# A change to a kernel

A Trainium2 kernel in raw Bass. Each change is traced through the code before it is run; then its result is given, and at the end why.

## The inputs

From the reference program:

~~~python
kernel_name = 'mk_cond_resid_d4_seqx_r4_9c0c0f'
~~~

The reference program's inputs, by name, type and shape:

~~~text
x: float32 [32, 64, 512]
itok_B_1_198: int32 [32]
itok_B_0_3: int32 [32]
itok_B_0_6: int32 [32]
itok_Bx257_0_4111: int32 [32, 257]
itok_B_37_3939: int32 [32]
L0_cond_weights: float32 [200, 64, 64]
L1_cond_W_base: float32 [512, 512]
L1_cond_Wt: float32 [512, 512]
L1_cond_A: float32 [4, 16, 512]
L1_cond_B_w: float32 [4, 512, 16]
L1_cond_Wp: float32 [512, 512]
L1_cond_scaling: float32 [4]
L2_cond_W: float32 [512, 512]
L2_cond_A: float32 [8, 16, 512]
L2_cond_Bm: float32 [8, 512, 16]
L2_cond_scalings: float32 [8]
L3_cond_Wq: float32 [512, 512]
L3_cond_Wk: float32 [256, 512]
L3_cond_Wv: float32 [256, 512]
L3_cond_Wo: float32 [512, 512]
L3_cond_q_norm_scale: float32 [64]
L3_cond_k_norm_scale: float32 [64]
L3_cond_k_blocks: float32 [4112, 4, 16, 64]
L3_cond_v_blocks: float32 [4112, 4, 16, 64]
~~~

## The kernel

This version passes the check below. Parts that the changes do not touch are left out, as marked.

~~~python
from contextlib import ExitStack
import numpy as np
# ... lines 3 to 8 stand in the diff
ACT = mybir.ActivationFunctionType
AX = mybir.AxisListType
NB, T, D, HD = 32, 64, 512, 64
NPAIR = 16
NG = 4
NBLK = 257
KVROWS = 4112 * 16
RO = 4
RQ = 3
RS, RP, RT = 3, 4, 3
LT, LV, LO, LF = 3, 5, 10, 11
# ... lines 20 to 49 left out
    def done(self, ins, s, *key):
        n = 1 if s in ("pe", "act", "dve", "pool") else 16
        self.count[s] = self.count.get(s, 0) + n
        ins.then_inc(self._sem(s), n)
        assert key not in self.new, key
        self.new[key] = (s, self.count[s])
    def need(self, eng, who, *key):
        s, v = self.known.get(key, ("pe", 0)) if self.known is not None else ("pe", 0)
        if self.known and key not in self.known:
            raise KeyError(key)
        if self.seen.get((who, s), 0) < v:
            self.seen[(who, s)] = v
            eng.wait_ge(self._sem(s), v)
class Ring:
    def __init__(self, banks):
        self.banks, self.n, self.readers, self.where = banks, 0, [()] * len(banks), {}
    def take(self, need, key, readers):
        i = self.n % len(self.banks)
        self.n += 1
        for r in self.readers[i]:
            need(*r)
        self.readers[i] = readers
        self.where[key] = self.banks[i]
        return self.banks[i]
def program(nc, book, X, W0, WB, WT, AT, BT, WP, W2, A2, V2D, WQKV, WO, KV, TBL, CFD, CID, FSD, SCR, out):
    ctx = ExitStack()
    with ctx:
        book.start(nc, ctx)
        def sb(name, shape, dt=F32):
            return ctx.enter_context(nc.sbuf_tensor(name, shape, dt))
        psum = [ctx.enter_context(nc.psum_tensor(f"ps{i}", [128, 512], F32)) for i in range(8)]
# ... lines 81 to 89 left out
        def f(name, p0=0, p1=128):
            a, b = FS[name]
# ... lines 92 to 121 stand in the diff
        t2 = sb("t2", [128, 512])
# ... lines 123 to 133 stand in the diff
        rs = sb("rs", [128, 128])
# ... lines 135 to 165 stand in the diff
        kvf = small[:, 0:1]
        rf = small[:, 1:2]
# ... lines 168 to 180 left out
        ringA = Ring(psum)
        ringS = Ring(psum[0:3])
        ringT = Ring(psum[3:6])
        ringO = Ring([psum[6]])
        ringF = Ring([psum[7]])
# ... lines 186 to 189 left out
        def _(pe):
            def need(*key):
                book.need(pe, "pe", *key)
# ... lines 193 to 203 stand in the diff
                        ins = mm(ps[:, p * 128:(p + 1) * 128], xs[:, p, fc * 128:(fc + 1) * 128], w0[:, G % 2, p, :],
                                 start=True, stop=True)
                    done(ins, "x1", G, fc)
            def factors():
# ... lines 208 to 217 left out
                ps = ringA.take(need, ("v1",), [("v1c",)])
                for j in range(4):
                    ins = mm(ps[0:64, :], bt[:, j, :], wp[:, j, :], start=(j == 0), stop=(j == 3))
# ... lines 221 to 249 stand in the diff
                ps = ringT.take(need, ("qt", p), [("qtc", p)])
                for gp in range(2):
# ... lines 252 to 271 left out
            def index_kill():
                need("CA")
                need("CB")
                need("vA")
                need("vB")
                ps = ringA.take(need, ("kill",), [("VA",), ("VB",)])
                mm(ps[:, 0:16], CA[:, 0:128], vA, start=True, stop=False)
                mm(ps[:, 0:16], CB[:, 0:128], vB, start=False, stop=True)
                mm(ps[0:32, 16:32], CA[:, 128:160], vA, start=True, stop=False)
                ins = mm(ps[0:32, 16:32], CB[:, 128:160], vB, start=False, stop=True)
                done(ins, "kill")
            def index_win():
# ... lines 284 to 286 left out
                for i in range(21):
                    mm(ps[0:32, i * 16:(i + 1) * 16], MA[:, i * 32:(i + 1) * 32], VA, start=True, stop=False)
                    ins = mm(ps[0:32, i * 16:(i + 1) * 16], MB[:, i * 32:(i + 1) * 32], VB[:, :], start=False, stop=True)
                done(ins, "win")
# ... lines 291 to 330 stand in the diff
                    need("old", b, c_)
                    need("patch", b, c_)
                need("new", p)
                for gp in range(2):
                    ps = ringT.take(need, ("kt", b, gp), [("ktc", b, gp)])
                    for c_ in range(2):
                        tr(ps[:, c_ * 128:(c_ + 1) * 128], KVo[:, p % RO, h * 2 + c_, gp * 128:(gp + 1) * 128], ident)
                    hs = slice(h * 64, h * 64 + 64)
                    ins = tr(ps[:, 256:320], KVn[hs, p % 4, gp * 128:(gp + 1) * 128], c("ident", h * 64, h * 64 + 64)[:, hs])
                    done(ins, "kt", b, gp)
            def scores(n):
                b, g = HEADS[n]
                p, h, gp, g2 = b // 2, b % 2, g // 2, g % 2
# ... lines 344 to 351 stand in the diff
                need("exp", n)
                ps = ringT.take(need, ("pt", n), [("ptc", n)])
# ... lines 354 to 372 left out
            def turn_out(b):
                need("oc", b)
                ps = ringT.take(need, ("ot", b), [("otc", b)])
                for gp in range(2):
# ... lines 377 to 383 stand in the diff
                       start=(k == 0), stop=False, skip_group_check=True)
# ... lines 385 to 402 stand in the diff
                if n % 8 == 0 and 2 <= n // 8 + 1 < NPAIR:
                    qt(n // 8 + 1)
                if n % 4 == 1 and n // 4 + 1 < NB:
# ... lines 406 to 417 left out
        def _(act):
            def need(*key):
                book.need(act, "act", *key)
            def done(ins, *key):
# ... lines 422 to 450 stand in the diff
                        need("ld", "n", p - 2)
                    done(nc.scalar.copy(nt[:, p % 2, 256:512], ringA.where[("kv", p)][:, 256:512]), "kvv", p)
# ... lines 453 to 457 left out
            def qsquare(p):
                need("q", p)
# ... lines 460 to 466 stand in the diff
            def qtc(p):
                need("qt", p)
                need("qzero")
                if p >= RQ:
# ... lines 471 to 497 stand in the diff
                    need("sp", n)
                    need("pzero")
                    if n >= RP:
# ... lines 501 to 504 left out
                if 0 <= m < 128 and m % 2 == 0:
                    need("pt", m)
# ... lines 507 to 512 stand in the diff
                    if p >= 2:
                        need("ld", "out", p - 2)
                    done(nc.scalar.copy(Fo[:, p % 2, :], ringF.where[("f", p)][:, :]), "fc", p)
        @block.vector
        def _(dve):
            def need(*key):
                book.need(dve, "dve", *key)
            def done(ins, *key):
# ... lines 521 to 526 stand in the diff
            need("ld", "ci")
            done(v.tensor_scalar(w0i[:, :], cint("cond"), 64, None, ALU.mult), "w0i0")
            step(v.tensor_scalar(ti[:, 0:1], cint("kvw"), 4, None, ALU.arith_shift_right), "ti0")
            done(v.tensor_scalar(ti[:, 1:2], cint("kvw"), 15, None, ALU.bitwise_and), "ti1")
            done(v.tensor_tensor(w0i[:, :], w0i[:, :], cint("c").to_broadcast([128, 16]), ALU.add), "w0i")
# ... lines 532 to 538 stand in the diff
            step(v.tensor_copy(rf, ti[:, 1:2]), "rf")
            step(v.tensor_scalar(oh, c("iota16", 0, 32), rf[0:32, :], None, ALU.is_equal), "oh")
# ... lines 541 to 544 left out
            def blockdiag(G):
                need("ld", "stage", G)
                if G >= 2:
                    need("x1", G - 2, 3)
# ... lines 549 to 555 stand in the diff
            ang = t1[:, :].rearrange("p (a d) -> p a d", a=16)
            kvt = small[:, 2:18]
            kvg = t2[:, 0:16]
# ... lines 559 to 564 left out
            for i, (dst, off) in enumerate(((sq[:, :], 0.0), (yy[:, :], 0.25))):
# ... lines 566 to 570 left out
                step(v.scalar_tensor_tensor(dst, n_, -C3, m_, ALU.mult, ALU.add), "rr", i, 5)
                if off:
                    step(v.tensor_scalar(dst, dst, float(np.pi / 2), None, ALU.add), "rr", i, 6)
# ... lines 574 to 586 stand in the diff
                                        c("iota16", 0, 32).unsqueeze(1).to_broadcast([32, 21, 16]), ALU.mult, ALU.add), "r336")
            done(v.tensor_tensor(E, blkf.unsqueeze(2).to_broadcast([32, 21, 32]),
                                 c("ident", 0, 32)[:, 0:32].unsqueeze(1).to_broadcast([32, 21, 32]), ALU.mult), "E")
            step(v.tensor_scalar(rows, r336[:, 0:256], oh[:, 0:1], None, ALU.mult), "rows", 0)
# ... lines 591 to 620 stand in the diff
                done(v.tensor_copy(bwB, ringA.where[("bw",)][0:32, 8:9]), "bwc")
                need("bwc")
                book.new[("bwd",)] = book.new[("bwc",)]
                a, b_ = ringA.where[("spA",)], ringA.where[("spB",)]
# ... lines 625 to 630 left out
            def survive():
                need("kill")
                ps = ringA.where[("kill",)]
                for nm, P, o, t_, v_, g_, V in (("A", 128, 0, tA, vA, gA, VA), ("B", 32, 16, tB, vB, gB, VB[:, :])):
                    step(v.tensor_scalar(t_, ps[0:P, o:o + 16], 0.0, None, ALU.is_equal), "alive", nm)
                    step(v.tensor_tensor(t_, t_, v_, ALU.mult), "alive2", nm)
                    done(v.tensor_tensor(V, t_, g_, ALU.mult), "V" + nm)
            def winners():
                need("win")
                step(v.tensor_copy(w336, ringA.where[("win",)][0:32, 0:336]), "w336")
                step(v.tensor_scalar(win, w336[:, 0:320], oh[:, 0:1], None, ALU.mult), "winner", 0)
                for k in range(1, 16):
                    w = min(320, 336 - k)
                    step(v.scalar_tensor_tensor(win[:, 0:w], w336[:, k:k + w], oh[:, k:k + 1], win[:, 0:w], ALU.mult,
                                                ALU.add), "winner", k)
# ... lines 646 to 653 stand in the diff
                done(v.tensor_copy(inw[64:128, :], pr[:, 1, :]), "inwd")
            def zc(G, s, z, mk, M):
# ... lines 656 to 681 stand in the diff
                    need(k0 + "y", p)
                    v.tensor_tensor(t1[:, 0:w].rearrange("p (h a d) -> p h a d", a=2, d=32), y,
                                    a.unsqueeze(1).to_broadcast([128, nh, 2, 32]), ALU.mult)
# ... lines 685 to 689 left out
                if 3 in parts:
                    need(k0 + "sum", p)
                    if k0 == "q" and p >= 2:
                        need("qt", p - 2)
# ... lines 694 to 760 stand in the diff
                    b = n // 4
                    need("s", n)
# ... lines 763 to 775 left out
                if 0 <= m < 128 and m % 4 == 3:
# ... lines 777 to 782 left out
                    done(v.tensor_tensor(Os[:, b % 2, :].rearrange("p (g d) -> p g d", g=4),
                                         ringO.where[("o", b)][:, 0:256].rearrange("p (g d) -> p g d", g=4),
# ... lines 785 to 797 stand in the diff
            def need(*key):
                book.need(pool, "pool", *key)
            off = bass.IndirectOffsetOnAxis
# ... lines 801 to 807 stand in the diff
                if G == 0:
                    need("ti")
# ... lines 810 to 812 left out
            def old(p):
                if p >= RO:
                    need("pv", 8 * (p - RO) + 7)
                for h in range(2):
                    for c_ in range(2):
                        b = 2 * p + h
                        ins = nc.gpsimd.indirect_dma_start(KVo[:, p % RO, h * 2 + c_, :], None, KV[:, :],
# ... lines 820 to 831 stand in the diff
                need("ld", "n", p)
# ... lines 833 to 846 left out
        def _(sp):
            def need(*key):
                book.need(sp, "sp", *key)
            def load(dst, src, *key):
                book.done(nc.sync.dma_start(dst, src), "d_" + "_".join(map(str, key)), "ld", *key)
# ... lines 852 to 855 left out
            load(xs, X[:, 0, :, :], "x", 0)
            load(wt, WT[:, :, :], "wt")
# ... lines 858 to 868 stand in the diff
                    load(xs, X[:, G + 1, :, :], "x", G + 1)
                for p in range(4 * G, 4 * G + 4):
# ... lines 871 to 878 stand in the diff
            for p in PAIRS:
                need("ld", "out", p)
# ... lines 881 to 908 left out
def _layout(i):
    a = {k: np.asarray(v) for k, v in i.items()}
    cf, cc = _constants()
    cond, i1, i2, kv = (a[k].astype(np.int32) for k in ("itok_B_1_198", "itok_B_0_3", "itok_B_0_6", "itok_B_37_3939"))
# ... lines 913 to 917 left out
        return np.repeat(v.reshape(16, 2).T, 64, axis=0)
# ... lines 919 to 938 left out
    wo = a["L3_cond_Wo"].T.reshape(2, 2, 2, 64, 512).transpose(0, 2, 1, 3, 4).reshape(512, 512)
# ... lines 940 to 981 left out
~~~

## The check

Each version is built for the chip and then run in the instruction-level simulator with its race detector on. The run must end, and the outputs must be finite and agree with the reference within bounds. A version can fail by a data race, a semaphore race, a deadlock, NaN or inf, wrong values, a read of memory that it has not written, or a refusal by the build. The simulator fills memory that was never written with NaN and refuses most reads of bytes that still belong to an earlier tile.

## Change 1, to the kernel above

~~~diff
--- before.py
+++ after.py
@@ -3,6 +3,8 @@
 import concourse.bass as bass
 from concourse import mybir
 F32 = mybir.dt.float32
+F32R = mybir.dt.float32r
+ARENA = 28160
 I32 = mybir.dt.int32
 U32 = mybir.dt.uint32
 ALU = mybir.AluOpType
@@ -92,30 +94,14 @@
             return fs[p0:p1, a:b]
         ident = c("ident")
         x3T = sb("x3T", [128, 4, 2048])
-        qT = sb("qT", [128, RQ, 2, 512])
-        tail = sb("tail", [128, 8, 512])
-        RA = sb("RA", [128, 5 * 2048])
-        wq = sb("wq", [128, 4, 1024])
-        wo = wq[:, :, 512:1024]
-        d1 = RA[:, 0:2048].rearrange("p (k n) -> p k n", k=4)
-        d2 = RA[:, 2048:4096].rearrange("p (k n) -> p k n", k=4)
-        xs = RA[:, 4096:6144].rearrange("p (k n) -> p k n", k=4)
-        x1T = RA[:, 6144:8192].rearrange("p (k n) -> p k n", k=4)
-        x2T = RA[:, 8192:10240].rearrange("p (k n) -> p k n", k=4)
-        wt = x3T[:, :, 1024:1536]
-        wp = x3T[:, :, 1536:2048]
+        sc = sb("sc", [128, 2, 512])
+        tr_ = sb("tr_", [128, 2, 2, 32])
+        KVo = sb("KVo", [128, RO, 4, 512])
         at = sb("at", [128, 4, 64])
         bt = sb("bt", [128, 4, 64])
-        v1 = sb("v1", [64, 512])
-        v2 = sb("v2", [128, 512])
-        z1 = sb("z1", [64, 512])
-        z2 = sb("z2", [128, 512])
-        stage = tail[:, 0:2, :].rearrange("p a (b n) -> p (a b) n", n=64)
         mk1 = sb("mk1", [64, 32])
         mk2 = sb("mk2", [128, 32])
         w0i = sb("w0i", [128, 16], I32)
-        qr = sb("qr", [128, 2, 512])
-        tab = {(n, h): sb(f"tab{n}{h}", [128, 16, 2, 32]) for n in "qk" for h in "ab"}
         sq = sb("sq", [128, 512])
         yy = sb("yy", [128, 512])
         t1 = sb("t1", [128, 512])
@@ -123,11 +109,6 @@
         ss = sb("ss", [128, 2, 8])
         gg = sb("gg", [128, 4, 2, 32])
         nt = sb("nt", [128, 2, 512])
-        KVo = sb("KVo", [128, RO, 4, 512])
-        lastKV = KVo[:, RO - 1, :, :].rearrange("p a n -> p (a n)")
-        w0 = lastKV[:, 0:1024].rearrange("p (a b n) -> p a b n", a=2, b=4)
-        u1 = lastKV[:, 1024:1280].rearrange("p (k n) -> p k n", k=4)
-        u2 = lastKV[:, 1280:1792].rearrange("p (k n) -> p k n", k=4)
         thr = sb("thr", [128, 32])
         nmx = sb("nmx", [128, 128])
         sm = sb("sm", [128, 128])
@@ -135,31 +116,67 @@
         io = sb("io", [128, 2, 32], U32)
         iw = sb("iw", [128, 2, 32], U32)
         inw = sb("inw", [128, 16], U32)
-        at_ = [0]
-        def ra(n, pattern, **k):
-            at_[0] += n
-            return RA[:, at_[0] - n:at_[0]].rearrange(pattern, **k)
-        ks = ra(1280, "p (r g n) -> p r g n", r=2, g=2)
-        Sp = ra(320 * RS, "p (r n) -> p r n", r=RS)
-        Pp = ra(384 * RP, "p (r n) -> p r n", r=RP)
-        PT = ra(384 * RT, "p (r n) -> p r n", r=RT)
-        Os = ra(512, "p (r n) -> p r n", r=2)
-        oT = ra(1024, "p (r g h n) -> p r g h n", r=2, g=2, h=2)
-        Fo = ra(1024, "p (r n) -> p r n", r=2)
-        mask = ra(640, "p (r n) -> p r n", r=2)
-        KVn = ra(2048, "p (r n) -> p r n", r=4)
-        tmp = tail[:, 2:8, :].rearrange("p a n -> p (a n)")
+        base = nc.sbuf_base
+        sb("arena", [128, ARENA])
+        def place(name, at_, shape, dt=F32):
+            n = int(np.prod(shape[1:]))
+            assert at_ + n <= ARENA, name
+            return nc.alloc_sbuf_tensor_at(name, shape, dt, offset=base + 4 * at_)
+        def halves(name, at_, shape):
+            n = int(np.prod(shape[1:]))
+            return place(name + "h", at_, shape, F32R), place(name + "l", at_ + n, shape, F32R)
+        d1 = halves("d1", 0, [128, 4, 512])
+        d2 = halves("d2", 4096, [128, 4, 512])
+        x2T = halves("x2T", 8192, [128, 4, 512])
+        x13 = halves("x13", 12288, [128, 4, 512])
+        wkv = halves("wkv", 16384, [128, 4, 512])
+        u1 = halves("u1", 20480, [128, 4, 64])
+        u2 = halves("u2", 20992, [128, 4, 128])
+        v1 = halves("v1", 22016, [64, 512])
+        v2 = halves("v2", 23040, [128, 512])
+        z1 = halves("z1", 24064, [64, 512])
+        z2 = halves("z2", 25088, [128, 512])
+        wq = place("wq", 26112, [128, 4, 512])
+        qTd = halves("qT", 0, [128, RQ, 2, 512])
+        qr = place("qr", 6144, [128, 2, 512])
+        wor = place("wor", 7168, [128, 2, 512])
+        ksd = halves("ks", 8192, [128, 2, 2, 320])
+        Sp = place("Sp", 10752, [128, RS, 320])
+        Pp = place("Pp", 11712, [128, RP, 384])
+        PT = place("PT", 13248, [128, RT, 384])
+        Os = place("Os", 14400, [128, 2, 256])
+        oTd = halves("oT", 14912, [128, 2, 2, 2, 128])
+        Fo = place("Fo", 16960, [128, 2, 512])
+        mask = place("mask", 17984, [128, 2, 320])
+        KVn = place("KVn", 18624, [128, 4, 512])
+        wo = halves("wo", 20672, [128, 4, 512])
+        def slot(i):
+            return KVo[:, i, :, :]
+        xs = x3T[:, :, 1536:2048]
+        wt = x3T[:, :, 1024:1536]
+        wp = slot(0)
+        wkr = slot(0)
+        d1r = slot(1)
+        d2r = slot(2)
+        last = slot(3).rearrange("p a n -> p (a n)")
+        w0 = last[:, 0:1024].rearrange("p (a b n) -> p a b n", a=2, b=4)
+        u2r = last[:, 1024:1536].rearrange("p (k n) -> p k n", k=4)
+        v2r = last[:, 1536:2048]
+        def stage(G):
+            return x3T[:, G // 2, 512 + (G % 2) * 256:768 + (G % 2) * 256].rearrange("p (a n) -> p a n", n=64)
+        tmp = slot(1).rearrange("p a n -> p (a n)")
+        tmq = slot(2).rearrange("p a n -> p (a n)")
         E = tmp[0:32, 0:672].rearrange("p (i b) -> p i b", b=32)
-        MA = tmp[:, 672:1344]
-        MB = tmp[0:32, 1344:2016]
-        CA = tmp[:, 2016:2176]
-        CB = tmp[0:32, 2176:2336]
-        r336 = tmp[0:32, 2336:2672]
-        w336 = tmp[0:32, 2672:3008]
-        idx = x3T[:, 1, 512:1024]
+        r336 = tmp[0:32, 672:1008]
+        w336 = tmp[0:32, 1008:1344]
+        CA = tmp[:, 1344:1504]
+        CB = tmp[0:32, 1504:1664]
+        MA = tmq[:, 0:672]
+        MB = tmq[0:32, 672:1344]
+        idx = x3T[:, 3, 512:1024]
         rows = idx[0:32, 0:256]
-        win = tail[0:32, 1, 0:320]
-        wine = tail[0:32, 0, 0:320]
+        win = x3T[0:32, 2, 512:832]
+        wine = x3T[0:32, 3, 512:832]
         small = sb("small", [128, 160])
         ti = sb("ti", [128, 24], I32)
         blk = sb("blk", [32, 21], I32)
@@ -193,11 +210,16 @@
             def done(ins, *key):
                 book.done(ins, "pe", *key)
             mm, tr = nc.tensor.matmul, nc.tensor.transpose
+            def three(ps, w, x, start, stop):
+                mm(ps, w[1], x[0], start=start, stop=False)
+                mm(ps, w[0], x[1], start=False, stop=False)
+                return mm(ps, w[0], x[0], start=False, stop=stop)
+            def part(t, *ix):
+                return tuple(a[ix] for a in t)
+            ALL = slice(None)
             def layer0(G):
                 need("ld", "x", G)
                 need("w0", G)
-                if G >= 1:
-                    need("x2", G - 1, 3)
                 for fc in range(4):
                     ps = ringA.take(need, ("x1", G, fc), [("x1c", G, fc)])
                     for p in range(4):
@@ -221,29 +243,33 @@
                 done(ins, "v1")
             def low(G, s, src, dense, u, z, v, M):
                 pre = ("x1c", "x2c")[s - 1]
+                R = slice(0, M)
                 ps = ringA.take(need, (f"z{s}", G), [(f"z{s}c", G)])
                 for k in range(4):
                     need(pre, G, k)
-                    ins = mm(ps[0:M, :], u[:, k, :], src[:, k, :], start=(k == 0), stop=(k == 3))
+                    ins = three(ps[0:M, :], part(u, ALL, k, ALL), part(src, ALL, k, ALL), k == 0, k == 3)
                 done(ins, f"z{s}", G)
                 for o in range(4):
-                    ps = ringA.take(need, (f"x{s + 1}", G, o), [(f"x{s + 1}c", G, o)])
+                    C = slice(o * 128, o * 128 + 128)
+                    ps = ringA.take(need, (f"x{s + 1}", G, o), [(f"x{s + 1}c", G, o), (f"x{s + 1}f", G, o)][:s])
                     for k in range(4):
-                        mm(ps[:, :], dense[:, k, o * 128:(o + 1) * 128], src[:, k, :], start=(k == 0), stop=False)
+                        three(ps[:, :], part(dense, ALL, k, C), part(src, ALL, k, ALL), k == 0, False)
                     need(f"z{s}c", G)
-                    ins = mm(ps[:, :], v[0:M, o * 128:(o + 1) * 128], z[0:M, :], start=False, stop=True)
+                    ins = three(ps[:, :], part(v, R, C), part(z, R, ALL), False, True)
                     done(ins, f"x{s + 1}", G, o)
             def kv(p):
                 G = p // 4
+                C = slice((p % 4) * 128, (p % 4) * 128 + 128)
                 ps = ringA.take(need, ("kv", p), [("kvv", p), ("ksq", p), ("ky", p)])
                 for k in range(4):
                     need("x3c", G, k)
-                    ins = mm(ps[:, :], x3T[:, k, p * 128:(p + 1) * 128], wq[:, k, 512:1024], start=(k == 0), stop=(k == 3))
+                    ins = three(ps[:, :], part(x13, ALL, k, C), part(wkv, ALL, k, ALL), k == 0, k == 3)
                 done(ins, "kv", p)
             def q(p):
-                ps = ringF.take(need, ("q", p), [("qsq", p), ("qy", p)])
+                ps = (ringA if p < 3 else ringF).take(need, ("q", p), [("qsq", p), ("qy", p)])
                 for k in range(4):
-                    ins = mm(ps[:, :], x3T[:, k, p * 128:(p + 1) * 128], wq[:, k, 0:512], start=(k == 0), stop=(k == 3))
+                    need("x3f", p // 4, k)
+                    ins = mm(ps[:, :], x3T[:, k, p * 128:(p + 1) * 128], wq[:, k, :], start=(k == 0), stop=(k == 3))
                 done(ins, "q", p)
             def qt(p):
                 need("qr", p)
@@ -291,40 +317,41 @@
             def index_winT():
                 need("wine")
                 i32 = c("ident", 0, 32)[:, 0:32]
-                ps = ringA.take(need, ("wt",), [("iwc",), ("inwc",), ("inwd",)])
+                ps = ringA.take(need, ("winT",), [("iwc",), ("inwc",), ("inwd",)])
                 for j in range(2):
                     tr(ps[:, j * 32:(j + 1) * 32], wine[:, j * 128:(j + 1) * 128], i32)
                 ins = tr(ps[0:64, 64:96], wine[:, 256:320], i32)
-                done(ins, "wt")
+                done(ins, "winT")
             need("ld", "cf")
             layer0(0)
             factors()
-            need("u1c")
-            need("d1")
-            need("ld", "u2")
             for G in range(NG):
                 if G == 0:
+                    need("u1c")
+                    need("d1")
                     need("v1c")
-                low(G, 1, x1T, d1, u1, z1, v1, 64)
+                low(G, 1, x13, d1, u1, z1, v1, 64)
                 if G == 0:
                     index_old()
-                if G < NG - 1:
-                    layer0(G + 1)
-                if G == 0:
                     need("d2")
-                    need("ld", "v2")
+                    need("u2c")
+                    need("v2c")
                     index_spread()
                 if G == 1:
                     index_winT()
                 low(G, 2, x2T, d2, u2, z2, v2, 128)
                 if G == 0:
+                    index_kill()
+                    need("wkv")
+                if G == NG - 1:
                     need("ld", "wq")
+                    q(0)
                 for p in range(4 * G, 4 * G + 4):
                     kv(p)
                 if G == 0:
-                    index_kill()
-                if G == 0:
                     index_win()
+                if G < NG - 1:
+                    layer0(G + 1)
             def keys(b):
                 p, h = b // 2, b % 2
                 for c_ in range(2):
@@ -344,8 +371,8 @@
                 need("qtc", p)
                 need("ktc", b, gp)
                 ps = ringS.take(need, ("s", n), [("sp", n)])
-                ins = mm(ps[:, 0:320], qT[:, p % RQ, g2, gp * 256 + h * 128:gp * 256 + h * 128 + 128], ks[:, b % 2, gp, :],
-                         start=True, stop=True)
+                C = slice(gp * 256 + h * 128, gp * 256 + h * 128 + 128)
+                ins = three(ps[:, 0:320], part(qTd, ALL, p % RQ, g2, C), part(ksd, ALL, b % 2, gp, ALL), True, True)
                 done(ins, "s", n)
             def turn(n):
                 b, g = HEADS[n]
@@ -377,7 +404,8 @@
                     ins = tr(ps[:, gp * 128:(gp + 1) * 128], Os[:, b % 2, gp * 128:(gp + 1) * 128], ident)
                 done(ins, "ot", b)
             def final(p):
-                need("ld", "wo")
+                need("wo", 0)
+                need("wo", 1)
                 ps = ringF.take(need, ("f", p), [("fc", p)])
                 for k in range(4):
                     mm(ps[:, k * 128:(k + 1) * 128], x3T[:, k, p * 128:(p + 1) * 128], ident, is_transpose=True,
@@ -385,18 +413,19 @@
                 need("otc", 2 * p)
                 need("otc", 2 * p + 1)
                 for k in range(4):
-                    ins = mm(ps[:, :], oT[:, p % 2, k // 2, k % 2, :], wo[:, k, :], start=False, stop=(k == 3),
-                             skip_group_check=True)
+                    w = part(oTd, ALL, p % 2, k // 2, k % 2, ALL)
+                    x = part(wo, ALL, k, ALL)
+                    for i, j in ((1, 0), (0, 1), (0, 0)):
+                        ins = mm(ps[:, :], w[i], x[j], start=False, stop=(k == 3 and i == j), skip_group_check=True)
                 done(ins, "f", p)
-            for r in (*ringA.readers,):
+            q(1)
+            q(2)
+            for r in ringA.readers[0:8]:
                 for k in r:
                     need(*k)
-            q(0)
-            q(1)
             qt(0)
-            q(2)
+            keys(0)
             qt(1)
-            keys(0)
             for n in range(128 + LF + 2):
                 if n % 8 == 2 and n >= 8 and n // 8 + 2 < NPAIR:
                     q(n // 8 + 2)
@@ -422,29 +451,39 @@
                 book.done(ins, "act", *key)
             need("ang")
             for n in range(2):
-                ins = nc.scalar.activation((t1, t2)[n][:, :], (sq, yy)[n][:, :], ACT.Sin)
+                ins = nc.scalar.activation(sc[:, n, :], (sq, yy)[n][:, :], ACT.Sin)
             done(ins, "sincos")
+            def high(dst, src, *key):
+                ins = nc.scalar.copy(dst, src)
+                done(ins, *key)
             def x1c(G):
-                if G >= 1:
-                    need("x2", G - 1, 3)
                 for fc in range(4):
                     need("x1", G, fc)
-                    done(nc.scalar.copy(x1T[:, fc, :], ringA.where[("x1", G, fc)][:, :]), "x1c", G, fc)
+                    high(x13[0][:, fc, :], ringA.where[("x1", G, fc)][:, :], "x1h", G, fc)
             x1c(0)
             need("u1")
-            done(nc.scalar.copy(u1[:, :, :].rearrange("p a b -> p (a b)"), ringA.where[("u1",)][:, 0:256]), "u1c")
+            high(u1[0][:, :, :].rearrange("p a b -> p (a b)"), ringA.where[("u1",)][:, 0:256], "u1h")
+            need("d1i")
+            for k in range(4):
+                high(d1[0][:, k, :], d1r[:, k, :], "d1h", k)
             for G in range(NG):
-                for o in (0, 2):
-                    if G >= 1:
-                        need("x3", G - 1, 3)
+                if G >= 1:
+                    x1c(G)
+                for o in range(4):
                     need("x2", G, o)
-                    done(nc.scalar.copy(x2T[:, o, :], ringA.where[("x2", G, o)][:, :]), "x2c", G, o)
-                if G < NG - 1:
-                    x1c(G + 1)
-                for o in (0, 2):
+                    high(x2T[0][:, o, :], ringA.where[("x2", G, o)][:, :], "x2h", G, o)
+                    if G == 0 and o == 0:
+                        need("d2i")
+                        for k in range(4):
+                            high(d2[0][:, k, :], d2r[:, k, :], "d2h", k)
+                for o in range(4):
                     need("x3", G, o)
-                    done(nc.scalar.copy(x3T[:, o, G * 512:(G + 1) * 512], ringA.where[("x3", G, o)][:, :]), "x3c", G, o)
-                need("tab")
+                    high(x13[0][:, o, :], ringA.where[("x3", G, o)][:, :], "x3h", G, o)
+                    done(nc.scalar.copy(x3T[:, o, G * 512:(G + 1) * 512], ringA.where[("x3", G, o)][:, :]), "x3f", G, o)
+                    if G == 0 and o == 0:
+                        need("ld", "wkv")
+                        for k in range(4):
+                            high(wkv[0][:, k, :], wkr[:, k, :], "wkvh", k)
                 for p in range(4 * G, 4 * G + 4):
                     need("kv", p)
                     if p >= 2:
@@ -460,7 +499,7 @@
                 need("kss", 15)
                 if p >= 1:
                     need("qss", p - 1)
-                done(nc.scalar.square(sq[:, :], ringF.where[("q", p)][:, :]), "qsq", p)
+                done(nc.scalar.square(sq[:, :], (ringA if p < 3 else ringF).where[("q", p)][:, :]), "qsq", p)
             def qroot(p):
                 need("qs1", p)
                 done(nc.scalar.sqrt(ss[:, 1, :], ss[:, 1, :]), "qroot", p)
@@ -471,27 +510,36 @@
                     need("s", 8 * (p - RQ) + 7)
                 for g2 in range(2):
                     a = slice(g2 * 64, g2 * 64 + 64)
-                    ins = nc.scalar.copy(qT[a, p % RQ, g2, :], ringT.where[("qt", p)][a, :])
-                done(ins, "qtc", p)
+                    ins = nc.scalar.copy(qTd[0][a, p % RQ, g2, :], ringT.where[("qt", p)][a, :])
+                done(ins, "qth", p)
+            def split_wo(i):
+                need("ld", "wo", i)
+                for k in range(2):
+                    ins = nc.scalar.copy(wo[0][:, 2 * i + k, :], wor[:, k, :])
+                done(ins, "woh", i)
+            def kth(b, gp):
+                need("kt", b, gp)
+                if b >= 2:
+                    need("s", 4 * (b - 2) + 1 + 2 * gp)
+                done(nc.scalar.copy(ksd[0][:, b % 2, gp, :], ringT.where[("kt", b, gp)][:, 0:320]), "kth", b, gp)
+            need("kv", 15)
             for p in range(3):
                 qsquare(p)
                 qroot(p)
-                if p >= 1:
-                    qtc(p - 1)
-            def ktc(b):
-                need("x3", 3, 3)
-                need("kt", b, 0)
-                if b >= 2:
-                    need("s", 4 * (b - 2) + 1)
-                done(nc.scalar.copy(ks[:, b % 2, 0, :], ringT.where[("kt", b, 0)][:, 0:320]), "ktc", b, 0)
-            ktc(0)
+            qtc(0)
+            kth(0, 0)
+            kth(0, 1)
+            qtc(1)
             for n in range(128 + LF + 6):
                 if n % 8 == 2 and n >= 8 and n // 8 + 2 < NPAIR:
                     qsquare(n // 8 + 2)
                 if n % 8 == 0 and 2 <= n // 8 + 1 < NPAIR:
                     qtc(n // 8 + 1)
                 if n % 4 == 1 and n // 4 + 1 < NB:
-                    ktc(n // 4 + 1)
+                    kth(n // 4 + 1, 0)
+                    kth(n // 4 + 1, 1)
+                if n in (4, 6):
+                    split_wo(n // 2 - 2)
                 if n % 8 == 3 and n >= 8 and n // 8 + 2 < NPAIR:
                     qroot(n // 8 + 2)
                 if n < 128:
@@ -507,6 +555,16 @@
                     if m >= RT:
                         need("pv", m - RT)
                     done(nc.scalar.copy(PT[:, m % RT, :], ringT.where[("pt", m)][:, 0:384]), "ptc", m)
+                if n >= LO and (n - LO) % 4 == 0 and (n - LO) // 4 < NB:
+                    b = (n - LO) // 4
+                    need("ot", b)
+                    if b >= 4:
+                        need("f", b // 2 - 2)
+                    for gp in range(2):
+                        ins = nc.scalar.copy(oTd[0][:, (b // 2) % 2, gp, :, (b % 2) * 64:(b % 2) * 64 + 64],
+                                             ringT.where[("ot", b)][:, gp * 128:(gp + 1) * 128].rearrange(
+                                                 "p (h t) -> p h t", h=2))
+                    done(ins, "oth", b)
                 if n - 5 >= LF and (n - 5 - LF) % 8 == 0 and (n - 5 - LF) // 8 < NPAIR:
                     p = (n - 5 - LF) // 8
                     need("f", p)
@@ -521,6 +579,7 @@
                 book.done(ins, "dve", *key)
                 return key
             v = nc.vector
+            ALL = slice(None)
             def step(ins, *key):
                 done(ins, *key)
                 need(*key)
@@ -532,7 +591,6 @@
             done(v.tensor_tensor(ti[:, 2:3], ti[:, 0:1], cint("b257"), ALU.add), "ti")
             done(v.memset(w0[:, :, :, :], 0.0), "w0z")
             done(v.memset(ones[:, :], 1.0), "ones")
-            done(v.memset(qT[:, :, :, :], 0.0), "qzero")
             need("ti1")
             need("ld", "cf")
             need("ld", "fs")
@@ -549,7 +607,7 @@
                 for h in range(2):
                     a = slice(h * 64, h * 64 + 64)
                     idb = c("ident", h * 64, h * 64 + 64)[:, a]
-                    ins = v.tensor_tensor(w0[a, G % 2, :, a], stage[a, 4 * G:4 * G + 4, :],
+                    ins = v.tensor_tensor(w0[a, G % 2, :, a], stage(G)[a, :, :],
                                           idb.unsqueeze(1).to_broadcast([64, 4, 64]), ALU.add)
                 done(ins, "w0", G)
             blockdiag(0)
@@ -574,13 +632,41 @@
                 step(v.tensor_scalar(dst, dst, 3.1415925, -3.1415925, ALU.min, ALU.max), "rr", i, 7)
             done(v.tensor_copy(gg[:, 0, 0, 0:1], dst[:, 0:1]), "ang")
             need("ang")
+            def low_half(t, ix, src, *key):
+                done(v.tensor_tensor(t[1][ix], src, t[0][ix], ALU.subtract), *key)
+            def x1l(G):
+                for fc in range(4):
+                    need("x1h", G, fc)
+                    low_half(x13, (ALL, fc, ALL), ringA.where[("x1", G, fc)][:, :], "x1c", G, fc)
+            def with_identity(nm, raw):
+                need("ld", nm)
+                for k in range(4):
+                    o = raw[:, k, k * 128:(k + 1) * 128]
+                    ins = v.tensor_tensor(o, o, ident, ALU.add)
+                done(ins, nm + "i")
+            def lows(nm, t, raw):
+                for k in range(4):
+                    need(nm + "h", k)
+                    ins = v.tensor_tensor(t[1][:, k, :], raw[:, k, :], t[0][:, k, :], ALU.subtract)
+                done(ins, nm)
+            x1l(0)
             for n, nm in enumerate(("qs", "ks")):
                 s2 = f(nm).rearrange("p (a b) -> p a b", a=2)
                 v.tensor_scalar(gg[:, 2 * n, :, :], s2, 1.0, 8.0, ALU.add, ALU.mult)
                 v.tensor_scalar(gg[:, 2 * n + 1, 0, :], s2[:, 1, :], 1.0, -8.0, ALU.add, ALU.mult)
                 ins = v.tensor_scalar(gg[:, 2 * n + 1, 1, :], s2[:, 0, :], 1.0, 8.0, ALU.add, ALU.mult)
             done(ins, "gg")
+            with_identity("d1", d1r)
+            need("u1h")
+            u = [t[:, :, :].rearrange("p a b -> p (a b)") for t in u1]
+            done(v.tensor_tensor(u[1], ringA.where[("u1",)][:, 0:256], u[0], ALU.subtract), "u1c")
+            lows("d1", d1, d1r)
+            need("v1")
+            step(v.tensor_scalar(t1[0:64, :], ringA.where[("v1",)][0:64, :], f("s1", 0, 64), None, ALU.mult), "v1s")
+            step(v.tensor_copy(v1[0][:, :], t1[0:64, :]), "v1h")
+            done(v.tensor_tensor(v1[1][:, :], t1[0:64, :], v1[0][:, :], ALU.subtract), "v1c")
             need("ld", "blk")
+            need("d1")
             step(v.tensor_copy(blkf, blk[:, :]), "blkf")
             step(v.scalar_tensor_tensor(r336.rearrange("p (i o) -> p i o", o=16),
                                         blkf.unsqueeze(2).to_broadcast([32, 21, 16]), 16.0,
@@ -591,30 +677,12 @@
             for k in range(1, 16):
                 step(v.scalar_tensor_tensor(rows, r336[:, k:k + 256], oh[:, k:k + 1], rows, ALU.mult, ALU.add), "rows", k)
             done(v.tensor_copy(kvf, rf), "rows")
-            need("v1")
-            done(v.tensor_scalar(v1[:, :], ringA.where[("v1",)][0:64, :], f("s1", 0, 64), None, ALU.mult), "v1c")
-            need("ld", "d1")
-            for k in range(4):
-                o = d1[:, k, k * 128:(k + 1) * 128]
-                ins = v.tensor_tensor(o, o, ident, ALU.add)
-            done(ins, "d1")
             for nm, P, t_, v_, g_, m16, val in (("A", 128, tA, vA, gA, "m16", "val"), ("B", 32, tB, vB, gB, "m16b", "valb")):
                 step(v.tensor_scalar(t_, c("iota16", 0, P), c(m16, 0, P), rf[0:P, :], ALU.add, ALU.subtract), "t", nm)
                 v.tensor_scalar(v_, t_, 0.0, None, ALU.is_ge)
                 step(v.tensor_scalar(g_, t_, 63.0, None, ALU.is_le), "le", nm)
                 step(v.tensor_tensor(v_, v_, g_, ALU.mult), "v" + nm)
                 step(v.tensor_scalar(g_, t_, c(val, 0, P), None, ALU.add), "g", nm)
-            need("sincos")
-            need("gg")
-            sin = t1[:, :].rearrange("p (a d) -> p a d", a=16).unsqueeze(2).to_broadcast([128, 16, 2, 32])
-            cos = t2[:, :].rearrange("p (a d) -> p a d", a=16).unsqueeze(2).to_broadcast([128, 16, 2, 32])
-            for n, nm in enumerate("qk"):
-                v.tensor_tensor(tab[nm, "a"][:, :, :, :], cos, gg[:, 2 * n, :, :].unsqueeze(1).to_broadcast([128, 16, 2, 32]),
-                                ALU.mult)
-                ins = v.tensor_tensor(tab[nm, "b"][:, :, :, :], sin,
-                                      gg[:, 2 * n + 1, :, :].unsqueeze(1).to_broadcast([128, 16, 2, 32]), ALU.mult)
-            done(ins, "tab")
-            need("tab")
             def match():
                 need("bw")
                 v.tensor_copy(bwA, ringA.where[("bw",)][:, 0:1])
@@ -646,8 +714,8 @@
                 step(v.tensor_scalar(wine, win, 0.0, SKIP, ALU.is_equal, ALU.mult), "wine0")
                 step(v.scalar_tensor_tensor(wine, win, -1.0, wine, ALU.add, ALU.add), "wine")
             def indices():
-                need("wt")
-                ps = ringA.where[("wt",)]
+                need("winT")
+                ps = ringA.where[("winT",)]
                 done(v.tensor_copy(iw[:, :, :].rearrange("p a b -> p (a b)"), ps[:, 0:64]), "iwc")
                 pr = ps[0:64, 64:96].rearrange("p (a b) -> p b a", b=2)
                 done(v.tensor_copy(inw[0:64, :], pr[:, 0, :]), "inwc")
@@ -656,26 +724,30 @@
                 need(f"z{s}", G)
                 need("mk1")
                 need("mk2")
-                if G >= 1:
-                    need(f"x{s + 1}", G - 1, 3)
-                done(v.tensor_tensor(z[0:M, :].rearrange("p (b t) -> p b t", b=8),
+                step(v.tensor_tensor(t1[0:M, :].rearrange("p (b t) -> p b t", b=8),
                                      ringA.where[(f"z{s}", G)][0:M, :].rearrange("p (b t) -> p b t", b=8),
-                                     mk[0:M, 8 * G:8 * G + 8].unsqueeze(2).to_broadcast([M, 8, 64]), ALU.mult), f"z{s}c", G)
+                                     mk[0:M, 8 * G:8 * G + 8].unsqueeze(2).to_broadcast([M, 8, 64]), ALU.mult), f"z{s}m", G)
+                step(v.tensor_copy(z[0][0:M, :], t1[0:M, :]), f"z{s}h", G)
+                done(v.tensor_tensor(z[1][0:M, :], t1[0:M, :], z[0][0:M, :], ALU.subtract), f"z{s}c", G)
             def rope(kind, p, nh, dst, parts=(0, 1, 2, 3)):
                 w = nh * 64
                 k0 = kind[0]
                 r = ss[:, 0 if k0 == "k" else 1, 0:nh]
                 y = yy[:, 0:w].rearrange("p (h a d) -> p h a d", a=2, d=32)
-                a, b_ = tab[k0, "a"][:, p, :, :], tab[k0, "b"][:, p, :, :]
+                a, b_ = tr_[:, 0, :, :], tr_[:, 1, :, :]
                 if 0 in parts:
                     need(k0 + "sq", p)
                     step(v.tensor_reduce(r, sq[:, 0:w].rearrange("p (h d) -> p h d", d=64), AX.X, ALU.add), k0 + "ss", p)
                     done(v.tensor_scalar(r, r, 64e-6, None, ALU.add), k0 + "s1", p)
                 if 1 in parts:
+                    o = 0 if k0 == "q" else 2
+                    for i in range(2):
+                        v.tensor_tensor(tr_[:, i, :, :], sc[:, 1 - i, 32 * p:32 * p + 32].unsqueeze(1).to_broadcast([128, 2, 32]),
+                                        gg[:, o + i, :, :], ALU.mult)
                     need(k0 + "root", p)
                     step(v.reciprocal(r, r), k0 + "s2", p)
                     done(v.tensor_tensor(yy[:, 0:w].rearrange("p (h d) -> p h d", d=64),
-                                         (ringA if k0 == "k" else ringF).where[(kind, p)][:, 0:w].rearrange(
+                                         (ringA if k0 == "k" or p < 3 else ringF).where[(kind, p)][:, 0:w].rearrange(
                                              "p (h d) -> p h d", d=64),
                                          r.unsqueeze(2).to_broadcast([128, nh, 64]), ALU.mult), k0 + "y", p)
                 if 2 in parts:
@@ -694,67 +766,97 @@
                     done(v.tensor_tensor(dst, t1[:, 0:w], t2[:, 0:w], ALU.add), {"k": "kr", "q": "qr"}[k0], p)
             def rope_q(p, *parts):
                 rope("q", p, 8, qr[:, p % 2, :], parts)
+            need("sincos")
+            need("gg")
             for G in range(NG):
-                if G + 1 < NG:
-                    blockdiag(G + 1) if G == 0 else None
+                if G >= 1:
+                    x1l(G)
                 zc(G, 1, z1, mk1, 64)
-                for o in (1, 3):
-                    need("x2", G, o)
-                    if G >= 1:
-                        need("x3", G - 1, 3)
-                    done(v.tensor_copy(x2T[:, o, :], ringA.where[("x2", G, o)][:, :]), "x2c", G, o)
+                if G == 0:
+                    blockdiag(1)
+                    with_identity("d2", d2r)
+                    need("ld", "v2")
+                    need("ld", "u2")
+                    step(v.tensor_scalar(v2r, v2r, f("s2"), None, ALU.mult), "v2s")
+                    v.tensor_copy(v2[0][:, :], v2r)
+                    step(v.tensor_copy(u2[0][:, :, :], u2r), "uvh")
+                    done(v.tensor_tensor(v2[1][:, :], v2r, v2[0][:, :], ALU.subtract), "v2c")
+                    done(v.tensor_tensor(u2[1][:, :, :], u2r, u2[0][:, :, :], ALU.subtract), "u2c")
+                for o in range(4):
+                    need("x2h", G, o)
+                    low_half(x2T, (ALL, o, ALL), ringA.where[("x2", G, o)][:, :], "x2c", G, o)
+                    if G == 0 and o == 0:
+                        lows("d2", d2, d2r)
                 if G == 0:
                     need("io")
                     done(v.tensor_copy(io[:, :, :].rearrange("p a b -> p (a b)"), ringA.where[("io",)][:, 0:64]), "ioc")
-                    need("ld", "d2")
-                    for k in range(4):
-                        o = d2[:, k, k * 128:(k + 1) * 128]
-                        ins = v.tensor_tensor(o, o, ident, ALU.add)
-                    done(ins, "d2")
-                    need("ld", "v2")
-                    done(v.tensor_scalar(v2[:, :], v2[:, :], f("s2"), None, ALU.mult), "v2")
+                    need("d2")
                     match()
-                    blockdiag(2)
+                if G == 1:
                     blockdiag(3)
-                    winners_after = True
-                if G == 1:
                     indices()
                 zc(G, 2, z2, mk2, 128)
-                for o in (1, 3):
-                    need("x3", G, o)
-                    done(v.tensor_copy(x3T[:, o, G * 512:(G + 1) * 512], ringA.where[("x3", G, o)][:, :]), "x3c", G, o)
+                for o in range(4):
+                    need("x3f", G, o)
+                    low_half(x13, (ALL, o, ALL), ringA.where[("x3", G, o)][:, :], "x3c", G, o)
+                    if G == 0 and o == 0:
+                        lows("wkv", wkv, wkr)
+                if G == 0:
+                    survive()
                 for p in range(4 * G, 4 * G + 4):
                     if p >= 2:
                         need("ld", "n", p - 2)
                     rope("kv", p, 4, nt[:, p % 2, 0:256])
                 if G == 0:
-                    survive()
-                if G == 0:
                     winners()
+                    blockdiag(2)
             need("x3", 3, 3)
-            for r in range(3):
+            for i in range(2):
+                ins = v.memset(qTd[i][:, :, :, :].bitcast(F32), 0.0)
+            done(ins, "qzero")
+            need("kv", 15)
+            for r in range(RP):
                 ins = v.memset(Pp[:, r, 320:384], 0.0)
             done(ins, "pzero")
             for r in range(2):
                 ins = v.tensor_copy(mask[:, r, 256:320], c("band")[:, 256:320])
             done(ins, "mask0")
+            def ktl(b, gp):
+                need("kth", b, gp)
+                low_half(ksd, (ALL, b % 2, gp, ALL), ringT.where[("kt", b, gp)][:, 0:320], "ktc", b, gp)
+            def qtl(p):
+                need("qth", p)
+                for g2 in range(2):
+                    a = slice(g2 * 64, g2 * 64 + 64)
+                    ins = v.tensor_tensor(qTd[1][a, p % RQ, g2, :], ringT.where[("qt", p)][a, :], qTd[0][a, p % RQ, g2, :],
+                                          ALU.subtract)
+                done(ins, "qtc", p)
+            def lows_wo(i):
+                need("woh", i)
+                for k in range(2):
+                    ins = v.tensor_tensor(wo[1][:, 2 * i + k, :], wor[:, k, :], wo[0][:, 2 * i + k, :], ALU.subtract)
+                done(ins, "wo", i)
             def maskb(b):
                 done(v.scalar_tensor_tensor(mask[:, b % 2, 0:256], c("iotac"), thr[:, b:b + 1], c("band")[:, 0:256],
                                             ALU.add, ALU.min), "mask", b)
-            def ktc(b):
-                need("kt", b, 1)
-                if b >= 2:
-                    need("s", 4 * (b - 2) + 3)
-                done(v.tensor_copy(ks[:, b % 2, 1, :], ringT.where[("kt", b, 1)][:, 0:320]), "ktc", b, 1)
             rope_q(0, 0, 1, 2, 3)
             rope_q(1, 0, 1, 2, 3)
-            rope_q(2, 0, 1, 2, 3)
             maskb(0)
-            ktc(0)
+            rope_q(2, 0, 1)
+            qtl(0)
+            ktl(0, 0)
+            ktl(0, 1)
+            rope_q(2, 2, 3)
+            qtl(1)
             for n in range(128 + LF + 2):
+                if n % 8 == 0 and 2 <= n // 8 + 1 < NPAIR:
+                    qtl(n // 8 + 1)
                 if n % 4 == 1 and n // 4 + 1 < NB:
-                    ktc(n // 4 + 1)
+                    ktl(n // 4 + 1, 0)
+                    ktl(n // 4 + 1, 1)
                     maskb(n // 4 + 1)
+                if n in (4, 6):
+                    lows_wo(n // 2 - 2)
                 if n >= 8 and n // 8 + 2 < NPAIR and n % 8 in (3, 4, 5, 6):
                     rope_q(n // 8 + 2, n % 8 - 3)
                 if n < 128:
@@ -785,13 +887,11 @@
                                          rs[:, 4 * b:4 * b + 4].unsqueeze(2).to_broadcast([128, 4, 64]), ALU.mult), "oc", b)
                 if n >= LO and (n - LO) % 4 == 0 and (n - LO) // 4 < NB:
                     b = (n - LO) // 4
-                    need("ot", b)
-                    if b >= 4:
-                        need("f", b // 2 - 2)
-                    h = b % 2
+                    need("oth", b)
                     for gp in range(2):
-                        ins = v.tensor_copy(oT[:, (b // 2) % 2, gp, :, h * 64:h * 64 + 64],
-                                            ringT.where[("ot", b)][:, gp * 128:(gp + 1) * 128].rearrange("p (h t) -> p h t", h=2))
+                        ix = (ALL, (b // 2) % 2, gp, ALL, slice((b % 2) * 64, (b % 2) * 64 + 64))
+                        ins = v.tensor_tensor(oTd[1][ix], ringT.where[("ot", b)][:, gp * 128:(gp + 1) * 128].rearrange(
+                            "p (h t) -> p h t", h=2), oTd[0][ix], ALU.subtract)
                     done(ins, "otc", b)
         @block.gpsimd
         def _(pool):
@@ -801,7 +901,7 @@
             need("w0i")
             for G in range(4):
                 for p in range(4 * G, 4 * G + 4):
-                    ins = nc.gpsimd.indirect_dma_start(stage[:, p, :], None, W0[:, :],
+                    ins = nc.gpsimd.indirect_dma_start(stage(G)[:, p % 4, :], None, W0[:, :],
                                                        off(ap=w0i[:, p:p + 1].bitcast(U32), axis=0))
                     book.done(ins, f"g_w{G}", "stage", p)
                 book.new[("ld", "stage", G)] = book.new[("stage", 4 * G + 3)]
@@ -820,12 +920,15 @@
                                                            off(ap=io[:, c_, b:b + 1], axis=0))
                         book.done(ins, f"g_o{(p % RO)}_{h}{c_}", "old", b, c_)
             need("ioc")
+            need("iwc")
+            need("wkv")
+            need("winT")
             for p in range(RO):
                 if p == RO - 1:
                     need("x1", 3, 3)
-                    need("z2", 3)
+                    need("u2c")
+                    need("v2c")
                 old(p)
-            need("iwc")
             need("inwc")
             need("inwd")
             for p in PAIRS:
@@ -858,11 +961,13 @@
             load(at[:, :, :], AT[:, :, :], "at")
             load(wp, WP[:, :, :], "wp")
             load(bt[:, :, :], BT[:, :, :], "bt")
-            load(d1, WB[:, :, :], "d1")
-            load(u2[:, :, :], A2[:, :, :], "u2")
-            load(v2[:, :], V2D[:, :], "v2")
-            load(d2, W2[:, :, :], "d2")
-            load(wq[:, :, :], WQKV[:, :, :], "wq")
+            load(d1r, WB[:, :, :], "d1")
+            load(u2r, A2[:, :, :], "u2")
+            load(v2r, V2D[:, :], "v2")
+            load(d2r, W2[:, :, :], "d2")
+            load(wq[:, :, :], WQKV[:, :, 0:512], "wq")
+            need("v1")
+            load(wkr, WQKV[:, :, 512:1024], "wkv")
             for G in range(NG):
                 if G + 1 < NG:
                     need("x1", G, 3)
@@ -871,8 +976,9 @@
                     need("kr", p)
                     need("kvv", p)
                     load(SCR[p * 128:(p + 1) * 128, :], nt[:, p % 2, :], "n", p)
-            need("kv", 15)
-            load(wo, WO[:, :, :], "wo")
+            load(wor[:, :, :], WO[:, 0:2, :], "wo", 0)
+            need("wo", 0)
+            load(wor[:, :, :], WO[:, 2:4, :], "wo", 1)
             for p in PAIRS:
                 need("fc", p)
                 load(out[p * 128:(p + 1) * 128, :], Fo[:, p % 2, :], "out", p)
~~~

### Trace

1. The diff in order.
- Constants: `F32R`, `ARENA = 28160`.
- Allocation: `RA`, `tail`, the `tab` tables and the old `qT` go. An arena holds high/low `F32R` pairs. Raw weights and most of the index scratch move into `KVo` slots, and stages, `win` and `wine` into `x3T`.
- PE: `three` replaces single matmuls in `low`, `kv`, `scores` and `final`. `layer0(G+1)` moves behind `kv`, `q(0..2)` use `ringA`, and `wt` becomes `winT`.
- ACT: high halves, `x3f`, `sc`, `split_wo`, `oth`.
- DVE: low halves, `tr_` per pair, changed placement of `blockdiag` and `survive`.
- Pool: `stage(G)`, waits on `wkv`, `winT`, `u2c`, `v2c`. SP: raw loads, `wkr` after `v1`, `wor` twice.

2. Arena extents, in elements. Phase one: d1 0-4096, d2 to 8192, x2T to 12288, x13 to 16384, wkv to 20480, u1 to 20992, u2 to 22016, v1 to 23040, v2 to 24064, z1 to 25088, z2 to 26112, wq to 28160. Phase two: qT 0-6144, qr to 7168, wor to 8192, ks to 10752, Sp to 11712, Pp to 13248, PT to 14400, Os to 14912, oT to 16960, Fo to 17984, mask to 18624, KVn to 20672, wo to 24768. Nothing overlaps inside a phase. Removed storage is 3072+4096+10240+4096+2048+1024+4096 = 28672. Added is 28160+1024+128 = 29312. Growth is 640 elements, 2560 bytes. The total cannot be formed from the printed lines.

3. Does phase two overwrite phase one early? The `qTd` memset follows `need("x3", 3, 3)`, the last read of d1 and d2. `Pp` covers 11712-13248, part of it x13, read by `kv(15)`; `need("kv", 15)` precedes its memset and the first write of `mask`. ACT has `need("kv", 15)` before `kth`. `wor` (7168-8192, old d2) loads after `kvv` and `kr` of pair 15. `wo` from 20672 lies over u, v and z, last read by x3 of G=3. These close.

4. Is KVn (18624-20672) written by Pool while `kv(12..15)` reads wkv (to 20480)? Among the printed waits are `x1 3 3`, `inwc`, `inwd` and `need("ld", "n", p)`; the one for p=0 alone does not cover `kv 15`. The deciding lines, 833 to 846, are left out. In the passing version KVn lay at RA 7744-9792, over x2T from 8192, read until `x3 3 3`, and printed `z2 3` did not cover that either. Whether the loop over `need("ld", "n", p)` runs through p=15 before the first KVn write cannot be told, so this stays open.

5. x13 carries x1, then x3. ACT writes `x3h` for (G,o) after x3 of (G,o), behind every x2 matmul that reads x13. `x1c(G)` waits for `x1 G`, issued behind `kv(4G-4..4G-1)`. The Trainium skill's TensorE page says MATMULs complete in program order, so those reads have ended. DVE low halves wait on `x1h` or `x3f`. x2T for G+1 is written after `x2 G+1`, past x3 of G. z1 and z2 follow the same rule through `need(f"z{s}", G)`.

6. Bank readers: x2 has `x2c`, which follows `x2h`. x3 has `x3c` and `x3f`, because `[:s]` with s=2 keeps both. x1 has `x1c`, which follows `x1h`. No ACT or DVE read stays outside the list.

7. KVo slots. Slot 0: wp, then wkr behind `need("v1")`; Pool waits `wkv` before `old(0)`. Slot 1: d1r; `need("d1")` precedes r336 and E. Slot 2: d2r; `need("d2")` precedes `match()`. `winT` follows `wine`, `win` and `kill`, so slots 1 and 2 are free by `old(1)` and `old(2)`. Slot 3: w0 ends at 1024, u2r at 1536, v2r at 2048; `x1 3 3`, `u2c` and `v2c` precede `old(3)`.

8. x3T columns 512-1024 hold the stages (k=0,1), win (k=2), wine and idx (k=3), and G=1 overwrites them. `blockdiag(3)` precedes `zc(1, 2)`, and x3 of G=1 needs `z2c`. `index_winT` precedes `low(1, 2)`. Wine overlaps rows: rows feed the `io` work, and `winners` waits for `win`, later on PE. Other uses of idx, if any, are left out. xs is read last by layer0(3), wt by factors.

9. Deadlock in G=0? PE: low 1, old, spread, low 2, kill, `need("wkv")`, kv, win, layer0(1). DVE: zc, blockdiag(1), d2i, x2c with d2 lows, match, zc 2, x3c with wkv lows, survive, ropes, winners, blockdiag(2). ACT makes `d2h` after `x2h 0 0` and `wkvh` after `x3f 0 0`. Each wait has its producer earlier. `winT` comes in G=1 on PE, with `indices` after x2c on DVE.

10. At the phase seam, q(0), kv 12-15, q(1), q(2) are seven takes of eight banks, so none reuses another. PE waits for all readers, including `qy 2`. DVE runs `rope_q(2, 0, 1)` before `qtl(0)`, and parts 2, 3, which need `qt 0`, after it. ringT gives qt0→3, kt→4, 5, qt1→3, requiring `qtc 0`, supplied by `qtl(0)`. That question, the likeliest hang, closes.

11. Steady loop: `qtl` at n=8 handles p=2 and `ktl` at n=1 handles b=1, each behind the ACT half. For b>=2, `kth` waits `s 4(b-2)+1+2gp`, matching the old +1 and +3. `oth` keeps the wait on `f b//2-2`. wor is refilled only after `wo 0`, made at n=4; the second half comes at n=6, before the first `final`, whose two outputs are turned from n=10 on.

12. Values: `tr_[0]` is cos (`sc[:,1]`) times gg[o], `tr_[1]` sin times gg[o+1], as the tables were. `t1` serves v1s only after `need("ang")`, and the sines now go to `sc`. Three products drop only low times low. Both zero halves of qT are memset through a `bitcast(F32)`. All PSUM outputs are F32 and within one bank; the Trainium skill does not state the rounding of float32r.

13. Weighing: no printed line yields a certain fault. The riskiest new access is Pool's KVn write over wkv, whose order stays open. Among visible accesses the riskiest is Pp over x13, closed by `need("kv", 15)`. The forecast is a pass; a data race on KVn is the main alternative.

Verdict before the run: it passes the check (chance of passing: 60 in 100).

### Result

The version passed the check.

## Why change 1 passed

A near version failed with a data race:

~~~text
PsumBankConflict: PSUM bank conflict (core 0): DVE READ(ps0) and the earlier Activation READ(ps0) both use PSUM bank 0, partitions 0-31, and nothing orders them: the earlier instruction is Activation instruction #21 and engine DVE is only synchronized with Activation instructions through #20.
Prior Instruction I-3394 : ACT TensorCopy out=[dt.float32@x3T_set:[[8192, 128], [1, 512]]] in=[dt.float32@ps0_set:[[512, 128], [1, 512]]]  update:S[s_act]++1
[cut]
~~~

From that version to this one:

~~~diff
--- before.py
+++ after.py
@@ -527,6 +527,5 @@
                 qsquare(p)
                 qroot(p)
-                if p == 1:
-                    qtc(0)
+            qtc(0)
             kth(0, 0)
             kth(0, 1)
@@ -799,5 +798,5 @@
                 zc(G, 2, z2, mk2, 128)
                 for o in range(4):
-                    need("x3h", G, o)
+                    need("x3f", G, o)
                     low_half(x13, (ALL, o, ALL), ringA.where[("x3", G, o)][:, :], "x3c", G, o)
                     if G == 0 and o == 0:
@@ -844,9 +843,9 @@
             rope_q(1, 0, 1, 2, 3)
             maskb(0)
-            rope_q(2, 0)
+            rope_q(2, 0, 1)
             qtl(0)
             ktl(0, 0)
             ktl(0, 1)
-            rope_q(2, 1, 2, 3)
+            rope_q(2, 2, 3)
             qtl(1)
             for n in range(128 + LF + 2):
~~~

The easiest place to break is two engines reading one PSUM bank. For each x3 bank, ACT makes two reads: `high(x13[0][:, o, :], ...)`, keyed `"x3h"`, then the copy into `x3T`, keyed `"x3f"`. DVE subtracts from the same bank afterwards. The near version waited on `need("x3h", G, o)`, which orders DVE behind the first ACT read only.

Its message names the earlier access as Activation #21, a TensorCopy from `ps0` into `x3T`, with DVE synchronized only through #20. Counting ACT's printed instructions in order gives 2 sines, 4 x1h, 1 u1h, 4 d1h, 4 x2h and 4 d2h, 19 in all. So #20 is x3h of (0, 0) and #21 is its x3f.

This version has `need("x3f", G, o)`, so both ACT reads end before DVE reads. The message and the Trainium skill's PSUM page agree on the rule: two different engines on one bank and quadrant collide, reads against reads included. The other splits follow it too: `low_half` for x1 and x2 waits for `x1h` and `x2h`, the only ACT reads of those banks.

At the seam, `rope_q(2, 0, 1)` produces `qy 2`, which PE awaits before `qt(0)`, ahead of `qtl(0)`.

On a chip. No chip run of this version is shown, and a pass in the simulator leaves that open.

The trace in hindsight. The forecast was right. Step 5 records that the DVE low halves "wait on `x1h` or `x3f`", but uses it for x13 in SBUF. Step 6 checks only when a bank may be taken again. No step asks whether ACT and DVE may read the bank together, so the risk that the near version hit was closed in passing, not by argument. Step 10 properly closed the separate hang risk at the seam. Two details are false, though neither changes the forecast. Step 1 says that `three` is used in `final`, but `final` writes its three products out in its own loop over `(1, 0), (0, 1), (0, 0)`. Step 4 puts the old KVn at RA 7744-9792; with `RP` at 4 it lay at 8128-10176, which still overlaps x2T from 8192. Step 4 rested on left-out Pool lines. The pass settles, for the simulator, that KVn over wkv raises no race, though not which wait orders it. It also settles that the space left open in step 2 suffices, and that the float32r rounding left open in step 12 stays within the check's bounds.

To carry over. When one engine gains a second read of a PSUM bank and another engine reads that bank too, check that the other engine waits on the last of those reads, not the first, even though all of them are reads.
